# Cross-attention rotary embedding computed from pair-swapped weight copies inside one projection stage, with new job priorities, chunk split and PSUM evacuation policy

A Trainium2 kernel in raw Bass, reviewed for correctness before it was run.

## The reference

~~~python
import numpy as np
import jax
import jax.numpy as jnp
def _softmax(x, axis=-1):
    return jax.nn.softmax(x, axis=axis)
def _gelu(x):
    return jax.nn.gelu(x, approximate=True)
def _silu(x):
    return jax.nn.silu(x)
def _sigmoid(x):
    return jax.nn.sigmoid(x)
def _layernorm(x, axis=-1, eps=1e-05):
    m = jnp.mean(x, axis=axis, keepdims=True)
    v = jnp.var(x, axis=axis, keepdims=True)
    return (x - m) / jnp.sqrt(v + eps)
def _scatter_add(tgt, idx, src, axis=0):
    return tgt.at[idx].add(src)
def _segment_sum(src, seg, n):
    return jax.ops.segment_sum(src, seg, n)
kernel_name = 'mk_decoder_preln_d1_seqx_r8_994773'
def setup_inputs(seed: int=0):
    np.random.seed(seed)
    _w = jnp.asarray
    def _rec_inputs():
        import jax
        import jax.numpy as jnp
        _rk = jax.random.key(seed)
        x = -0.0002928 + 1 * jax.random.normal(jax.random.fold_in(_rk, 1), (32, 128, 128), jnp.float32)
        _lenS = 128 - jax.random.randint(jax.random.fold_in(_rk, 7), (32,), 0, max(1, 128 // 4) + 1, jnp.int32)
        _lenS2 = 128 - jax.random.randint(jax.random.fold_in(_rk, 8), (32,), 0, max(1, 128 // 4) + 1, jnp.int32)
        _ctx_1024P = jax.random.normal(jax.random.fold_in(_rk, 11), (32, 16, 128), jnp.float32)
        _ctx_1024c = jax.random.dirichlet(jax.random.fold_in(_rk, 511), 0.3 * jnp.ones((16,), jnp.float32), (32, 128))
        _ctx_1024t = jnp.einsum('bsk,bkd->bsd', _ctx_1024c, _ctx_1024P)
        _ctx_1024t = _ctx_1024t * jax.lax.rsqrt(jnp.mean(jnp.square(_ctx_1024t)) + 1e-12) * 0.953939
        ctx_1024 = -1.39393e-06 + 0.999914 * (_ctx_1024t + 0.3 * jax.random.normal(jax.random.fold_in(_rk, 611), (32, 128, 128), jnp.float32))
        return (x, ctx_1024)
    x, ctx_1024 = _rec_inputs()
    def _L0_attn_setup():
        import jax, jax.numpy as jnp
        import numpy as np
        N_HEAD = 16
        WINDOW = 128
        CAUSAL = False
        def _window_attention(x, w_in, b_in, w_out, b_out):
            B, T, D = x.shape
            H = N_HEAD
            hd = D // H
            scale = 1.0 / jnp.sqrt(jnp.float32(hd))
            qkv = jnp.einsum('btd,ed->bte', x, w_in) + b_in
            q, k, v = jnp.split(qkv, 3, axis=-1)
            q = q.reshape(B, T, H, hd).transpose(0, 2, 1, 3)
            k = k.reshape(B, T, H, hd).transpose(0, 2, 1, 3)
            v = v.reshape(B, T, H, hd).transpose(0, 2, 1, 3)
            scores = jnp.einsum('bhqd,bhkd->bhqk', q, k) * scale
            idx = jnp.arange(T)
            diff = idx[:, None] - idx[None, :]
            if CAUSAL:
                allowed = (diff >= 0) & (diff <= WINDOW)
            else:
                allowed = jnp.abs(diff) <= WINDOW
            NEG = jnp.float32(-1e+30)
            scores = jnp.where(allowed[None, None, :, :], scores, NEG)
            attn = jax.nn.softmax(scores, axis=-1)
            ctx = jnp.einsum('bhqk,bhkd->bhqd', attn, v)
            ctx = ctx.transpose(0, 2, 1, 3).reshape(B, T, D)
            out = jnp.einsum('btd,ed->bte', ctx, w_out) + b_out
            return x + out
        key = jax.random.key(seed)
        ks = jax.random.split(key, 5)
        B, T, D = (1, 512, 128)
        x = jax.random.normal(ks[0], (B, T, D), dtype=jnp.float32)
        w_in = jax.random.normal(ks[1], (3 * D, D), dtype=jnp.float32) * 0.02
        b_in = jax.random.normal(ks[2], (3 * D,), dtype=jnp.float32) * 0.02
        w_out = jax.random.normal(ks[3], (D, D), dtype=jnp.float32) * 0.02
        b_out = jax.random.normal(ks[4], (D,), dtype=jnp.float32) * 0.02
        return {'x': x, 'w_in': w_in, 'b_in': b_in, 'w_out': w_out, 'b_out': b_out}
    _L0_attn_all = _L0_attn_setup()
    _L0_attn_in = {k: v for k, v in _L0_attn_all.items() if k in ('w_in', 'b_in', 'w_out', 'b_out')}
    del _L0_attn_all
    def _L0_xattn_setup():
        import jax, jax.numpy as jnp
        import numpy as np
        B, L, DIM = (2, 256, 128)
        H, DH, W = (16, 64, 32)
        ROPE_BASE = 10000.0
        def _rope(x):
            l, d = (x.shape[1], x.shape[3])
            freqs = 1.0 / ROPE_BASE ** (jnp.arange(0, d, 2, dtype=jnp.float32) / d)
            ang = jnp.arange(l, dtype=jnp.float32)[:, None] * freqs[None, :]
            cos = jnp.cos(ang)[None, :, None, :].astype(x.dtype)
            sin = jnp.sin(ang)[None, :, None, :].astype(x.dtype)
            xe, xo = (x[..., 0::2], x[..., 1::2])
            ye = xe * cos - xo * sin
            yo = xe * sin + xo * cos
            return jnp.stack([ye, yo], axis=-1).reshape(x.shape)
        key = jax.random.key(seed)
        ks = jax.random.split(key, 7)
        sh = (B, L, DIM)
        return {'q': jax.random.normal(ks[0], sh, jnp.float32), 'k': jax.random.normal(ks[1], sh, jnp.float32), 'v': jax.random.normal(ks[2], sh, jnp.float32), 'wq': jax.random.normal(ks[3], (H * DH, DIM), jnp.float32) * 0.02, 'wk': jax.random.normal(ks[4], (H * DH, DIM), jnp.float32) * 0.02, 'wv': jax.random.normal(ks[5], (H * DH, DIM), jnp.float32) * 0.02, 'wo': jax.random.normal(ks[6], (DIM, H * DH), jnp.float32) * 0.02}
    _L0_xattn_all = _L0_xattn_setup()
    _L0_xattn_in = {k: v for k, v in _L0_xattn_all.items() if k in ('wq', 'wk', 'wv', 'wo')}
    del _L0_xattn_all
    def _L0_ffn_setup():
        import jax, jax.numpy as jnp
        import numpy as np
        B, T, C, H, E = (1, 32, 128, 256, 8)
        STD = 0.02
        key = jax.random.key(seed)
        ks = jax.random.split(key, 8)
        f32 = jnp.float32
        return {'x': jax.random.normal(ks[0], (B, T, C), f32), 'up': jax.random.normal(ks[1], (E, H, C), f32) * STD, 'gate': jax.random.normal(ks[2], (E, H, C), f32) * STD, 'down': jax.random.normal(ks[3], (E, C, H), f32) * STD, 'router': jax.random.normal(ks[4], (E, C), f32) * STD, 'w_up_s': jax.random.normal(ks[5], (H, C), f32) * STD, 'w_gate_s': jax.random.normal(ks[6], (H, C), f32) * STD, 'w_down_s': jax.random.normal(ks[7], (C, H), f32) * STD}
    _L0_ffn_all = _L0_ffn_setup()
    _L0_ffn_in = {k: v for k, v in _L0_ffn_all.items() if k in ('up', 'gate', 'down', 'router', 'w_up_s', 'w_gate_s', 'w_down_s')}
    del _L0_ffn_all
    return {'x': x, 'ctx_1024': ctx_1024, 'L0_attn_w_in': _L0_attn_in['w_in'], 'L0_attn_b_in': _L0_attn_in['b_in'], 'L0_attn_w_out': _L0_attn_in['w_out'], 'L0_attn_b_out': _L0_attn_in['b_out'], 'L0_xattn_wq': _L0_xattn_in['wq'], 'L0_xattn_wk': _L0_xattn_in['wk'], 'L0_xattn_wv': _L0_xattn_in['wv'], 'L0_xattn_wo': _L0_xattn_in['wo'], 'L0_ffn_up': _L0_ffn_in['up'], 'L0_ffn_gate': _L0_ffn_in['gate'], 'L0_ffn_down': _L0_ffn_in['down'], 'L0_ffn_router': _L0_ffn_in['router'], 'L0_ffn_w_up_s': _L0_ffn_in['w_up_s'], 'L0_ffn_w_gate_s': _L0_ffn_in['w_gate_s'], 'L0_ffn_w_down_s': _L0_ffn_in['w_down_s']}
def reference(x, ctx_1024, L0_attn_w_in, L0_attn_b_in, L0_attn_w_out, L0_attn_b_out, L0_xattn_wq, L0_xattn_wk, L0_xattn_wv, L0_xattn_wo, L0_ffn_up, L0_ffn_gate, L0_ffn_down, L0_ffn_router, L0_ffn_w_up_s, L0_ffn_w_gate_s, L0_ffn_w_down_s):
    import jax
    import jax.numpy as jnp
    def _L0_attn_ref(x, w_in, b_in, w_out, b_out):
        import jax, jax.numpy as jnp
        import numpy as np
        N_HEAD = 16
        WINDOW = 128
        CAUSAL = False
        def _window_attention(x, w_in, b_in, w_out, b_out):
            B, T, D = x.shape
            H = N_HEAD
            hd = D // H
            scale = 1.0 / jnp.sqrt(jnp.float32(hd))
            qkv = jnp.einsum('btd,ed->bte', x, w_in) + b_in
            q, k, v = jnp.split(qkv, 3, axis=-1)
            q = q.reshape(B, T, H, hd).transpose(0, 2, 1, 3)
            k = k.reshape(B, T, H, hd).transpose(0, 2, 1, 3)
            v = v.reshape(B, T, H, hd).transpose(0, 2, 1, 3)
            scores = jnp.einsum('bhqd,bhkd->bhqk', q, k) * scale
            idx = jnp.arange(T)
            diff = idx[:, None] - idx[None, :]
            if CAUSAL:
                allowed = (diff >= 0) & (diff <= WINDOW)
            else:
                allowed = jnp.abs(diff) <= WINDOW
            NEG = jnp.float32(-1e+30)
            scores = jnp.where(allowed[None, None, :, :], scores, NEG)
            attn = jax.nn.softmax(scores, axis=-1)
            ctx = jnp.einsum('bhqk,bhkd->bhqd', attn, v)
            ctx = ctx.transpose(0, 2, 1, 3).reshape(B, T, D)
            out = jnp.einsum('btd,ed->bte', ctx, w_out) + b_out
            return x + out
        return _window_attention(x, w_in, b_in, w_out, b_out)
    def _L0_xattn_ref(q, k, v, wq, wk, wv, wo):
        import jax, jax.numpy as jnp
        import numpy as np
        B, L, DIM = (2, 256, 128)
        H, DH, W = (16, 64, 32)
        ROPE_BASE = 10000.0
        def _rope(x):
            l, d = (x.shape[1], x.shape[3])
            freqs = 1.0 / ROPE_BASE ** (jnp.arange(0, d, 2, dtype=jnp.float32) / d)
            ang = jnp.arange(l, dtype=jnp.float32)[:, None] * freqs[None, :]
            cos = jnp.cos(ang)[None, :, None, :].astype(x.dtype)
            sin = jnp.sin(ang)[None, :, None, :].astype(x.dtype)
            xe, xo = (x[..., 0::2], x[..., 1::2])
            ye = xe * cos - xo * sin
            yo = xe * sin + xo * cos
            return jnp.stack([ye, yo], axis=-1).reshape(x.shape)
        b, l, _ = q.shape
        qh = (q @ wq.T).reshape(b, l, H, DH)
        kh = (k @ wk.T).reshape(b, l, H, DH)
        vh = (v @ wv.T).reshape(b, l, H, DH).transpose(0, 2, 1, 3)
        qh = _rope(qh).transpose(0, 2, 1, 3)
        kh = _rope(kh).transpose(0, 2, 1, 3)
        scores = jnp.einsum('bhqd,bhkd->bhqk', qh, kh) * DH ** (-0.5)
        i = jnp.arange(l)[:, None]
        j = jnp.arange(l)[None, :]
        window_mask = (j <= i) & (j >= i - W)
        scores = jnp.where(window_mask, scores, -1e+30)
        probs = jax.nn.softmax(scores, axis=-1)
        out = jnp.einsum('bhqk,bhkd->bhqd', probs, vh)
        out = out.transpose(0, 2, 1, 3).reshape(b, l, H * DH)
        return out @ wo.T
    def _L0_ffn_ref(x, up, gate, down, router, w_up_s, w_gate_s, w_down_s):
        import jax, jax.numpy as jnp
        import numpy as np
        B, T, C, H, E = (1, 32, 128, 256, 8)
        STD = 0.02
        b, t, c = x.shape
        x_ = x.reshape(b * t, c)
        logits = x_ @ router.T
        idx = jnp.argmax(logits, axis=-1)
        onehot = jax.nn.one_hot(idx, router.shape[0], dtype=x.dtype)
        u = jnp.einsum('bc,ehc->ebh', x_, up)
        g = jnp.einsum('bc,ehc->ebh', x_, gate)
        h = jax.nn.silu(g) * u
        ye = jnp.einsum('ebh,ech->ebc', h, down)
        y = jnp.einsum('ebc,be->bc', ye, onehot)
        ys = jax.nn.silu(x_ @ w_gate_s.T) * (x_ @ w_up_s.T) @ w_down_s.T
        return (y + ys).reshape(b, t, c)
    x = x + _L0_attn_ref(_layernorm(x, axis=-1), L0_attn_w_in, L0_attn_b_in, L0_attn_w_out, L0_attn_b_out)
    x = x + _L0_xattn_ref(_layernorm(x, axis=-1), ctx_1024, ctx_1024, L0_xattn_wq, L0_xattn_wk, L0_xattn_wv, L0_xattn_wo)
    x = x + _L0_ffn_ref(_layernorm(x, axis=-1), L0_ffn_up, L0_ffn_gate, L0_ffn_down, L0_ffn_router, L0_ffn_w_up_s, L0_ffn_w_gate_s, L0_ffn_w_down_s)
    return x
_drawn_inputs = setup_inputs
def setup_inputs(seed=0):
    import zlib
    import numpy as np
    out = dict(_drawn_inputs(seed))
    spreads = {}
    factors = {'L0_attn_w_in': 8.0,
     'L0_attn_b_in': 8.0,
     'L0_attn_w_out': 8.0,
     'L0_attn_b_out': 5.525,
     'L0_xattn_wq': 8.0,
     'L0_xattn_wk': 8.0,
     'L0_ffn_up': 8.0,
     'L0_ffn_gate': 8.0,
     'L0_ffn_down': 8.0,
     'L0_ffn_router': 8.0,
     'L0_ffn_w_up_s': 8.0,
     'L0_ffn_w_gate_s': 8.0,
     'L0_ffn_w_down_s': 8.0}
    for name, (base, spread) in spreads.items():
        noise = np.random.default_rng([zlib.crc32(name.encode()), seed]).standard_normal(out[name].shape)
        drawn = base * np.exp(spread * noise) if base else spread * noise
        out[name] = jnp.asarray(drawn.astype(out[name].dtype))
    for name, factor in factors.items():
        out[name] = (out[name] * factor).astype(out[name].dtype)
    return out
~~~

## The kernel before

This version passed the check below.

Parts that the change does not touch are left out, as marked.

~~~python
from contextlib import ExitStack
import concourse.bass as bass
from concourse import mybir
F32 = mybir.dt.float32
BF16 = mybir.dt.bfloat16
U32 = mybir.dt.uint32
ALU = mybir.AluOpType
ACT = mybir.ActivationFunctionType
AX = mybir.AxisListType
NB = 32
NH = 16
NE = 8
S_SELF = float(8.0 ** -0.5)
S_X = 0.125
CHUNKS = [20, 12]
DEPTH = 6
SINP = [0, 1, 0, 0]
LEAD = {"A": -0.7, "B1": -2.5, "B2": 0.75, "C": 0.4, "R": [-1.35, -0.2, -1.2, -1.2], "D": -2.6, "E": -2.25, "F": 1.15, "tile": 2.4, "rate": 0.425}
TILES = [n + 7 for n in CHUNKS]
NT = sum(TILES)
def on(*args, **kw):
    return args, kw
def op_activation(e, *x, **k):
    return e.activation(*x, **k)
def op_bn_aggr(e, *x, **k):
    return e.bn_aggr(*x, **k)
def op_bn_stats(e, *x, **k):
    return e.bn_stats(*x, **k)
def op_matmul(e, *x, **k):
    return e.matmul(*x, **k)
def op_max(e, *x, **k):
    return e.max(*x, **k)
def op_max_index(e, *x, **k):
# ... lines 34 to 38 left out
def op_scalar_tensor_tensor(e, *x, **k):
    return e.scalar_tensor_tensor(*x, **k)
def op_tensor_copy(e, *x, **k):
    return e.tensor_copy(*x, **k)
def op_tensor_reduce(e, *x, **k):
    return e.tensor_reduce(*x, **k)
def op_tensor_scalar(e, *x, **k):
    return e.tensor_scalar(*x, **k)
def op_tensor_tensor(e, *x, **k):
    return e.tensor_tensor(*x, **k)
def op_transpose(e, *x, **k):
    return e.transpose(*x, **k)
def op_load_expert(e, at, index_g, index_d):
    at.append(e.value_load(index_g, min_val=0, max_val=7 * 512))
    at.append(e.value_load(index_d, min_val=0, max_val=7 * 256))
def op_matmul_expert(e, out, lhsT, table, at):
    return e.matmul(out, lhsT, table[:, bass.ds(at[0], 512)], start=True, stop=True)
def op_matmul_expert2(e, out, lhs, table, at):
    e.matmul(out, lhs[:, 0, :], table[:, bass.ds(at[1], 128)], start=True, stop=False)
    return e.matmul(out, lhs[:, 1, :], table[:, bass.ds(at[1] + 128, 128)], start=False, stop=True)
def op_dma_start(e, *x):
    return e.dma_start(*x)
def op_scatter(e, out, index, in_):
    return e.indirect_dma_start(out=out, out_offset=bass.IndirectOffsetOnAxis(ap=index, axis=0), in_=in_,
                                in_offset=None)
def op_gather(e, out, in_, index):
    return e.indirect_dma_start(out=out, out_offset=None, in_=in_,
# ... lines 66 to 91 left out
DMA_NS = 2400
# ... lines 93 to 103 left out
class Queue:
    def __init__(self, sem, cost, lag):
        self.sem, self.n, self.ops, self.seen, self.cost, self.lag, self.clock = sem, 0, [], {}, cost, lag, 0
    def wait(self, *toks):
        for t in toks:
# ... lines 109 to 114 left out
            if self.seen.get(id(sem), 0) < val:
                self.seen[id(sem)] = val
                self.ops.append(lambda e, sem=sem, val=val: e.wait_ge(sem, val))
    def do(self, fn, what, *toks, sig=True):
        self.wait(*toks)
        self.clock = max(self.clock, when(toks)) + self.cost(fn, *what)
# ... lines 121 to 123 left out
        self.n += 1
        self.ops.append(lambda e: fn(e, *what[0], **what[1]).then_inc(self.sem, 1))
        return (self.sem, self.n, self.clock + self.lag)
    def dma(self, stream, out, in_, *toks):
        return self.dma_by(op_dma_start, stream, on(out, in_), *toks)
    def dma_by(self, fn, stream, what, *toks):
        self.wait(*toks)
        stream[1] += 16
        self.clock = max(self.clock, when(toks)) + (450 if fn is op_dma_start else 1000)
        self.ops.append(lambda e: fn(e, *what[0]).then_inc(stream[0], 16))
        return (stream[0], stream[1], self.clock + DMA_NS)
class Slot:
# ... lines 136 to 140 left out
class Ring:
# ... lines 142 to 150 left out
    def take(self):
        s = self.next()
        assert s, f"all buffers are held: {self.slots[0].ap}"
        self.at = (s.i + 1) % len(self.slots)
        s.held = True
        return s, s.free
class Banks(Ring):
    def next(self):
        return min((s for s in self.slots if not s.held), key=lambda s: when(s.free), default=None)
def build(nc, A):
    ctx = ExitStack()
    with ctx:
        def sb(name, shape, dt=F32):
            return ctx.enter_context(nc.sbuf_tensor(name, shape, dt))
        def sem(name):
            return ctx.enter_context(nc.semaphore(name))
        def stream(name):
            return [sem(name), 0]
        pe, dve, act, pool, sp = (Queue(sem(f"q_{n}"), cost, lag) for n, cost, lag in (
            ("pe", pe_ns, 200), ("dve", dve_ns, 140), ("act", act_ns, 180), ("pool", pool_ns, 90), ("sp", None, 0)))
        P = ctx.enter_context(nc.psum_tensor("P", [128, 8, 512], F32))
        bank = [P[:, k, :] for k in range(8)]
        ps = Banks(bank)
        ident = sb("ident", [128, 128])
        identb = sb("identb", [128, 128], BF16)
        cos = sb("cos", [128, 128])
        sin = sb("sin", [128, 128])
        mask = sb("mask", [128, 128], BF16)
        iota = sb("iota", [128, 8])
        zero = sb("zero", [128, 128])
        upper = sb("upper", [128, 128], BF16)
        ones = sb("ones", [128, 128], BF16)
        tri = sb("tri", [128, 8, 8])
        steps = sb("steps", [128, 32])
        OH = sb("OH", [128, NB, NE], BF16)
        pos = sb("pos", [128, NB], U32)
        exg = sb("exg", [128, NT], U32)
        exd = sb("exd", [128, NT], U32)
        nhalf = sb("nhalf", [128, 1])
        bqk = sb("bqk", [128, 2])
        bv = sb("bv", [128, 128])
        bo = sb("bo", [128, 128])
        winT = sb("winT", [128, 384])
        woutT = sb("woutT", [128, 128])
        wqT = sb("wqT", [128, 8, 128])
        wkT = sb("wkT", [128, 8, 128])
        wvT = sb("wvT", [128, 8, 128])
        woT = sb("woT", [128, 8, 128])
        rtT = sb("rtT", [128, 8])
        wgu = sb("wgu", [128, NE + 1, 512])
        wd = sb("wd", [128, NE + 1, 2, 128])
        xsum = sb("xsum", [128, NB, 128])
        stage = Ring([xsum[:, 8 * i:8 * i + 8, :] for i in range(4)])
        def staged(parts):
            s, free = stage.take()
            st = stage_stream[(stage.at - 1) % 4]
            for dst, src in parts:
                t = sp.dma(st, dst(s.ap), src, *free)
            return s, t
        stage_stream = [stream(f"d_st{i}") for i in range(4)]
        d_c = stream("d_c")
        for dst, src in ((ident, A["ident"]), (cos, A["cos"]), (sin, A["sin"]), (iota, A["iota"]),
                         (bqk, A["bqk"]), (bv, A["bvb"]),
                         (bo, A["bob"]), (steps, A["steps"]), (tri[:, :, :].rearrange("p a b -> p (a b)"), A["tri"])):
            t_c = sp.dma(d_c, dst[:, :], src)
        t_z = pool.do(op_memset, on(zero[:, :], 0.0))
        t_on = pool.do(op_memset, on(ones[:, :], 1.0))
        d_zero = stream("d_zero")
        t_idb = dve.do(op_tensor_copy, on(identb[:, :], ident[:, :]), t_c)
        t_nh = pool.do(op_memset, on(nhalf[:, :], -0.5))
        maskf, free = stage.take()
        st = stage_stream[(stage.at - 1) % 4]
        t = sp.dma(st, maskf.ap[:, 0, :], A["mask"])
        t_mask = dve.do(op_tensor_copy, on(mask[:, :], maskf.ap[:, 0, :]), t)
        maskf.release(t_mask)
        upf, free = stage.take()
        st = stage_stream[(stage.at - 1) % 4]
        t = sp.dma(st, upf.ap[:, 0, :], A["upper"])
        t_up = dve.do(op_tensor_copy, on(upper[:, :], upf.ap[:, 0, :]), t)
        upf.release(t_up)
        def evac(out, in_, *toks):
            if dve.clock <= act.clock:
                return dve.do(op_tensor_copy, on(out, in_), *toks)
            return act.do(op_activation, on(out, in_, ACT.Copy), *toks)
        def turn(s, t, n, outs, rows=128):
            done = []
            for b0 in range(0, n, 4):
                k = min(4, n - b0)
                p, pf = ps.take()
                for j in range(k):
                    tt = pe.do(op_transpose, on(p.ap[:, j * 128:j * 128 + rows],
                                                          s.ap[0:rows, b0 + j, :], ident[0:rows, 0:rows]),
                               t, t_c, *pf, sig=(j == k - 1))
                    pf = []
                ts = []
                for o, i in outs(b0, k, p.ap):
                    if ts:
                        ts = [dve.do(op_tensor_copy, on(o, i), tt, ts)]
                    else:
                        ts = [evac(o, i, tt)]
                p.release(*ts)
                done += ts
                last = tt
            s.release(last)
            return done
        def v3(ap, k):
            return ap[:, 0:k * 128].rearrange("p (a n) -> p a n", a=k)
        W = {}
        def setup_a():
            s, t = staged([(lambda a: a[:, 0:3, :], A["L0_attn_w_in"].rearrange("(a p) d -> p a d", p=128)),
                           (lambda a: a[:, 3, :], A["L0_attn_w_out"])])
            W["a"] = turn(s, t, 4, lambda b0, k, p: [
                (winT[:, 0:256].rearrange("p (j d h) -> p j h d", j=2, d=8),
                 p[:, 0:256].rearrange("p (j h d) -> p j h d", j=2, d=8)),
                (winT[:, 256:384], p[:, 256:384]), (woutT[:, :], p[:, 384:512])])
            yield [ps]
            for name, dst in (("L0_xattn_wk", wkT), ("L0_xattn_wq", wqT)):
                src = A[name].rearrange("(t h f e) d -> h e f t d", t=8, h=2, e=2)
                s, t = staged([(lambda a, q=2 * h + e: a[32 * q:32 * q + 32, :, :], src[h, e])
                               for h in range(2) for e in range(2)])
                W[name] = turn(s, t, 8, lambda b0, k, p, dst=dst: [(dst[:, b0:b0 + 4, :], v3(p, 4))])
                yield [ps]
            s, t = staged([(lambda a: a[:, :, :], A["L0_xattn_wv"].rearrange("(t p) d -> p t d", p=128))])
            W["wv"] = turn(s, t, 8, lambda b0, k, p: [(wvT[:, b0:b0 + 4, :], v3(p, 4))])
            yield [ps]
            s, t = staged([(lambda a: a[:, :, :], A["L0_xattn_wo"].rearrange("o (t p) -> o t p", p=128))])
            W["wo"] = turn(s, t, 8, lambda b0, k, p: [(woT[:, b0:b0 + 4, :], v3(p, 4))])
            yield [ps]
        def setup_f():
            s, t = staged([(lambda a: a[0:8, 0, :], A["L0_ffn_router"])])
            W["rt"] = turn(s, t, 1, lambda b0, k, p: [(rtT[:, :], p[:, 0:8])], rows=8)
            yield [ps]
            W["f"] = []
            for half in range(2):
                for q, name in ((0, "L0_ffn_gate"), (1, "L0_ffn_up")):
                    src = A[name][4 * half:4 * half + 4].rearrange("e (t p) c -> p (e t) c", p=128)
                    s, t = staged([(lambda a: a[:, :, :], src)])
                    W["f"] += turn(s, t, 8, lambda b0, k, p, q=q, half=half: [
                        (wgu[:, 4 * half + b0 // 2:4 * half + b0 // 2 + 2, 256 * q:256 * q + 256],
                         p[:, :].rearrange("p (e n) -> p e n", e=2))])
                    yield [ps]
                src = A["L0_ffn_down"][4 * half:4 * half + 4].rearrange("e c (t h) -> c e t h", t=2)
                s, t = staged([(lambda a: a[:, :, :].rearrange("p (e t) h -> p e t h", t=2), src)])
                W["f"] += turn(s, t, 8, lambda b0, k, p, half=half: [
                    (wd[:, 4 * half + b0 // 2:4 * half + b0 // 2 + 2, :, :].rearrange("p e t n -> p (e t) n"), v3(p, 4))])
                yield [ps]
            s, t = staged([(lambda a: a[:, 0:2, :], A["L0_ffn_w_gate_s"].rearrange("(t p) c -> p t c", p=128)),
                           (lambda a: a[:, 2:4, :], A["L0_ffn_w_up_s"].rearrange("(t p) c -> p t c", p=128)),
                           (lambda a: a[:, 4:6, :], A["L0_ffn_w_down_s"].rearrange("c (t h) -> c t h", t=2))])
            def outs(b0, k, p):
                if b0 == 0:
                    return [(wgu[:, NE, :], p[:, :])]
                return [(wd[:, NE, :, :], v3(p, 2))]
            W["f"] += turn(s, t, 6, outs)
            yield ()
        xs = Ring([sb(f"x{i}", [128, 128]) for i in range(3)])
        d_x = [stream(f"d_x{i}") for i in range(3)]
        cs = Ring([sb(f"cx{i}", [128, 128]) for i in range(2)])
        d_cx = [stream(f"d_cx{i}") for i in range(2)]
        xab = Ring([sb(f"xab{i}", [128, 128]) for i in range(5)])
# ... lines 311 to 319 left out
        vpad = Ring([sb(f"vpad{i}", [128, NH, 32]) for i in range(3)])
        QS = Ring([sb(f"QS{i}", [75, NH, 128], BF16) for i in range(3)])
        KS = [sb(f"KS{i}", [75, NH, 128], BF16) for i in range(3)]
        nm = Ring([sb(f"nm{i}", [128, 3, NH], BF16) for i in range(2)])
        nmf = [sb(f"nmf{i}", [128, 2, NH]) for i in range(2)]
        nmT = [sb(f"nmT{i}", [48, 128], BF16) for i in range(2)]
        PS = Ring([sb(f"PS{i}", [128, 4, 128]) for i in range(4)])
        oT = Ring([sb(f"oT{i}", [128, 512]) for i in range(2)])
        rs = Ring([sb(f"rs{i}", [128, NH]) for i in range(2)])
        cn = Ring([sb(f"cn{i}", [128, 128]) for i in range(2)])
        cnT = Ring([sb(f"cnT{i}", [128, 128]) for i in range(2)])
        x1 = Ring([sb(f"xi{i}", [128, 128]) for i in range(5)])
        lnr = Ring([sb(f"lnr{i}", [128, 128]) for i in range(3)])
        cT = Ring([sb(f"cT{i}", [128, 128]) for i in range(3)])
        cxT = Ring([sb(f"cxT{i}", [128, 128]) for i in range(2)])
        t12 = Ring([sb(f"t12_{i}", [128, 4, 128]) for i in range(4)])
        rot = Ring([sb(f"rot{i}", [128, 2, 8, 128]) for i in range(2)])
        V = Ring([sb(f"V{i}", [128, NH, 64]) for i in range(2)])
        mxs = Ring([sb(f"mxs{i}", [128, 16]) for i in range(2)])
        mx = Ring([sb(f"mx{i}", [128, 16]) for i in range(8)])
        PX = Ring([sb(f"PX{i}", [128, 4, 128]) for i in range(3)])
        PT = Ring([sb(f"PT{i}", [128, 4, 128]) for i in range(3)])
        oX = Ring([sb(f"oX{i}", [128, 4, 128]) for i in range(2)])
        erow = Ring([sb(f"er{i}", [128, 128]) for i in range(3)])
        d_er = [stream(f"d_er{i}") for i in range(3)]
        ers = Ring([sb(f"ers{i}", [128, 128]) for i in range(3)])
        d_ers = [stream(f"d_ers{i}") for i in range(3)]
        d_sc = [stream(f"d_sc{i}") for i in range(3)]
        xst = Ring([sb(f"xst{i}", [128, 128]) for i in range(3)])
        d_xst = [stream(f"d_xst{i}") for i in range(3)]
        yst = Ring([sb(f"yst{i}", [128, 128]) for i in range(3)])
# ... lines 351 to 368 left out
        for s in vpad.slots:
            a = dve.do(op_memset, on(s.ap[:, :, :], 0.0))
            t_vp.append(dve.do(op_memset, on(s.ap[:, :, 8:9], 1.0), a))
        t_ks = [dve.do(op_memset, on(k[:, :, :], 1.0)) for k in KS]
        t_ks = t_ks[-1]
# ... lines 374 to 378 left out
        def norm(x_ap, out, *toks):
# ... lines 380 to 389 left out
            return a
        def transp(src, dst, toks, ring):
            p, pf = ring.take()
            a = pe.do(op_transpose, on(p.ap[:, 0:128], src, ident[:, :]), *toks, *pf)
# ... lines 394 to 397 left out
        ST = {}
        passed = set()
        def stage_a(b):
# ... lines 401 to 446 left out
            K = KS[i]
            Z = A["z_qk"]
# ... lines 449 to 457 left out
        def stage_b1(b):
# ... lines 459 to 479 left out
            a = dve.do(op_tensor_copy, on(n.ap[:, 0, :], f[:, 0, :]), a)
            a = dve.do(op_tensor_tensor, on(f[:, 1, :], f[:, 0, :], n.ap[:, 0, :], ALU.subtract), a)
            a = dve.do(op_tensor_copy, on(n.ap[:, 1, :], f[:, 1, :]), a)
            a = dve.do(op_tensor_tensor, on(n.ap[:, 2, :], f[:, 1, :], n.ap[:, 1, :], ALU.subtract), a)
            yield [a, ps]
            p, pf = ps.take()
            pb = p.ap[0:48, 0:64].bitcast(BF16)
            a = pe.do(op_transpose, on(pb, n.ap[:, :, :].rearrange("p a h -> p (a h)"), identb[:, :]),
                      a, t_idb, *pf)
            c = act.do(op_activation, on(nmT[b % 2][:, :], pb, ACT.Copy), a, ST.get(("nmT", b % 2)))
            p.release(c)
            n.release(a)
            t = sp.dma(d_zn[b % 2], A["z_nm"][b], nmT[b % 2][:, :], c)
            tn = sp.dma(d_nm[b % 2], Q.ap[72:75, :, :], A["z_nm"][b].rearrange("(j h) t -> j h t", j=3), t)
            ST["nmT", b % 2] = t
            ST["B1", b] = tn
        def stage_b2(b):
            xa, t2, vp, tv, Q, K, td = ST["A", b]
            tn = ST["B1", b]
            yield [tn, ps]
            prev = []
            for g in range(4):
                p, pf = ps.take()
                for c in range(4):
                    h = 4 * g + c
                    t = pe.do(op_matmul, on(p.ap[:, c * 128:c * 128 + 128], K[0:75, h, :], Q.ap[0:75, h, :],
                                            start=True, stop=True), tn, *pf, sig=(c == 3))
                if g == 3:
                    Q.release(t)
                yield t
                s, sf = PS.take()
                te = act.do(op_activation, on(s.ap[:, :, :].rearrange("p h q -> p (h q)"), p.ap, ACT.Exp,
                                              scale=S_SELF), t, *sf)
                p.release(te)
                prev.append((s, te))
                yield [te, ps] if g == 3 else [ps]
            o, of = ps.take()
            for g in range(4):
                s, te = prev[g]
                for c in range(4):
                    h = 4 * g + c
                    tp = pe.do(op_matmul, on(o.ap[32 * c:32 * c + 32, g * 128:(g + 1) * 128], vp.ap[:, h, :],
                                             s.ap[:, c, :], start=True, stop=True), te, tv, *of, sig=(c == 3))
                s.release(tp)
            vp.release(tp)
            ot, otf = oT.take()
            c = evac(ot.ap[:, :], o.ap, tp, *otf)
            o.release(c)
            passed.add(("b2", b))
            yield [c, ps]
            p, pf = ps.take()
            for g in range(4):
                t = pe.do(op_transpose, on(p.ap[:, g * 128:g * 128 + 128], ot.ap[:, g * 128:g * 128 + 128],
                                                     ident[:, :]), c, *pf, sig=(g == 3))
                pf = []
            ot.release(t)
            pv = p.ap.rearrange("p (h d) -> p h d", h=NH)
            r, rf = rs.take()
            a = dve.do(op_reciprocal, on(r.ap[:, :].rearrange("p (h a) -> p h a", a=1), pv[:, :, 8:9]), t, *rf)
            n, nf = cn.take()
            a = dve.do(op_tensor_tensor, on(n.ap[:, :].rearrange("p (h d) -> p h d", h=NH), pv[:, :, 0:8],
                                                 r.ap[:, :].rearrange("p (h a) -> p h a", a=1).to_broadcast([128, NH, 8]),
                                                 ALU.mult), a, *nf)
            p.release(a)
            r.release(a)
            yield [a, ps]
            nt, ntf = cnT.take()
            tp, c = transp(n.ap[:, :], (nt.ap[:, :], ntf), [a], ps)
            n.release(tp)
            yield [c, ps]
            p, pf = ps.take()
            t = pe.do(op_matmul, on(p.ap[:, 0:128], nt.ap[:, :], woutT[:, :], start=True, stop=True), c, *pf)
            nt.release(t)
            x, xf = x1.take()
            a = dve.do(op_tensor_tensor, on(x.ap[:, :], p.ap[:, 0:128], xa.ap[:, :], ALU.add), t, t2, *xf)
            p.release(a)
            xa.release(a)
            yield a
            l, lf = lnr.take()
            tl = yield from norm(x.ap[:, :], (l.ap[:, :], lf), a)
            yield [tl, ps]
            ct, cf = cT.take()
            tp, c = transp(l.ap[:, :], (ct.ap[:, :], cf), [tl], ps)
            l.release(tp)
            ST["B", b] = (x, a, ct, c)
        def stage_c(b):
            if b + 1 < NB:
                load(b + 1, "c", cs, d_cx, "ctx_1024")
            cx, tcx = loads["c", b]
            yield [tcx, ps]
            xt, xf = cxT.take()
            tp, tk = transp(cx.ap[:, :], (xt.ap[:, :], xf), [tcx, t_c], ps)
            cx.release(tp)
            yield [tk, ps]
            ST["cx", b] = (xt, tk)
            v, vf = V.take()
            tv = []
            for half in range(2):
                p, pf = ps.take()
                t = pe.do(op_matmul, on(p.ap, xt.ap[:, :],
                                             wvT[:, 4 * half:4 * half + 4, :].rearrange("p a n -> p (a n)"),
                                             start=True, stop=True), tk, W["wv"], *pf)
                yield t
                c = evac(v.ap[:, 8 * half:8 * half + 8, :].rearrange("p h d -> p (h d)"), p.ap, t, *vf)
                p.release(c)
                tv.append(c)
                yield [ps]
            ST["C", b] = (v, tv, t)
        def stage_r(i):
            b, j, half = i // 4, 1 - i % 4 // 2, i % 2
            if j:
                src, ts = ST["cx", b]
                w, name = wkT, "L0_xattn_wk"
            else:
                _, _, src, ts = ST["B", b]
                w, name = wqT, "L0_xattn_wq"
            yield [ts, ps, rot] if i % 4 == 0 else [ts, ps]
            if i % 4 == 0:
                ST["rot", b] = (*rot.take(), [])
            R, Rf, tr = ST["rot", b]
            p, pf = ps.take()
            for c in range(4):
                t = pe.do(op_matmul, on(p.ap[:, c * 128:c * 128 + 128], w[:, 4 * half + c, :],
                                        src.ap[:, :], start=True, stop=True),
                          ts, W[name], *pf, sig=(c == 3))
            if half == 1:
                src.release(t, ST["C", b][2] if j else None)
            passed.add(("r", i))
            yield t
            r = R.ap[:, j, 4 * half:4 * half + 4, :]
            a1 = dve.do(op_tensor_tensor, on(
                r, p.ap.rearrange("p (c t) -> p c t", c=4),
                cos[:, :].rearrange("p (a t) -> p a t", a=1).to_broadcast([128, 4, 128]), ALU.mult), t, *Rf)
            yield [a1, t12]
            T, Tf = t12.take()
            for q in range(4):
                u = q ^ 1
                t = act.do(op_activation, on(T.ap[32 * q:32 * q + 32, :, :].rearrange("p c t -> p (c t)"),
                                             p.ap[32 * u:32 * u + 32, :], ACT.Copy), t, a1, *Tf, sig=(q == 3))
            p.release(t)
            yield t
            t = (pool if SINP[i % 4] else dve).do(op_tensor_tensor, on(
                T.ap[:, :, :], T.ap[:, :, :],
                sin[:, :].rearrange("p (a t) -> p a t", a=1).to_broadcast([128, 4, 128]), ALU.mult), t)
            yield t
            t = pool.do(op_tensor_tensor, on(r, r, T.ap[:, :, :], ALU.add), t)
            T.release(t)
            tr.append(t)
        def stage_d(b):
            v, tv, _ = ST["C", b]
            R, _, tr = ST["rot", b]
            x, tx1, _, _ = ST["B", b]
            yield [tr, ps]
            m, mf = mx.take()
            nb, nbf = mx.take()
            sm, smf = mx.take()
            ri, rif = mx.take()
            hist = {}
            outs = []
            for g in range(7):
                if g < 4:
                    p, pf = ps.take()
                    pe.do(op_matmul, on(p.ap.rearrange("p (c k) -> p c k", c=4), identb[:, :],
                                        mask[:, :].rearrange("p (a k) -> p a k", a=1).to_broadcast([128, 4, 128]),
                                        start=True, stop=False,
                                        skip_group_check=True), t_idb, t_mask, *pf, sig=False)
                    for c in range(4):
                        q = 4 * (g // 2) + c
                        lo = 64 * (g % 2)
                        t = pe.do(op_matmul, on(p.ap[:, c * 128:c * 128 + 128], R.ap[lo:lo + 64, 0, q, :],
                                                R.ap[lo:lo + 64, 1, q, :], start=False, stop=(c == 3),
                                                skip_group_check=True), tr, sig=(c == 3))
                    if g == 3:
                        R.release(t)
                yield [t, ps, oX] if g in (4, 6) else t
                if g < 4:
                    t = dve.do(op_tensor_reduce, on(m.ap[:, 4 * g:4 * g + 4],
                                                    p.ap.rearrange("p (h k) -> p h k", h=4), AX.X, ALU.max), t, *mf)
                    t = dve.do(op_tensor_scalar, on(nb.ap[:, 4 * g:4 * g + 4], m.ap[:, 4 * g:4 * g + 4], -S_X, None,
                                                    ALU.mult), t, *nbf)
                if 3 <= g and (g - 3) % 2:
                    k = g - 3
                    o, of = ps.take()
                    for c in range(4):
                        for u in range(2):
                            pt, to = hist[k - 1 + u]
                            h = 4 * (k - 1) + 2 * c + u
                            tp = pe.do(op_matmul, on(o.ap[64 * u:64 * u + 64, c * 128:c * 128 + 128], v.ap[:, h, :],
                                                     pt.ap[:, c, :], start=True, stop=True), to, tv, *of,
                                       sig=(c == 3 and u == 1))
                    hist[k][0].release(tp)
                    hist[k - 1][0].release(tp)
                    ox, oxf = oX.take()
                    to = evac(ox.ap[:, :, :].rearrange("p h q -> p (h q)"), o.ap, tp, *oxf)
                    o.release(to)
                    outs.append((ox, to))
# ... lines 676 to 727 left out
        def stage_e(b):
# ... lines 729 to 739 left out
            ST["E", b] = (y, a, et, c)
        def gated(p, T, Tf, H, Hf, t):
            t = act.do(op_activation, on(T.ap[:, 0, :], p.ap[:, 0:256], ACT.Tanh, scale=0.5), t, *Tf)
            t = dve.do(op_scalar_tensor_tensor, on(out=T.ap[:, 1, :], in0=T.ap[:, 0, :], scalar=1.0,
# ... lines 744 to 750 left out
        def stage_f(b):
# ... lines 752 to 756 left out
            U = lgu[b % 2]
# ... lines 758 to 785 left out
        def dispatch(k):
# ... lines 787 to 846 left out
            ST["pos", k] = d
        def tile(k, j):
            r0 = 128 * (j - sum(TILES[:k]))
            yield [xst]
# ... lines 851 to 872 left out
            G, Gf = hT.take()
            t = evac(G.ap[:, :, :].rearrange("p a n -> p (a n)"), p.ap[:, 0:256], t, *Gf)
            p.release(t)
            yield [t, ps, yst]
# ... lines 877 to 880 left out
            i = y.i
            t = evac(y.ap[:, :], p.ap[:, 0:128], t, *yf)
            p.release(t)
            t = sp.dma(d_yst[i], A["z_ys"][k][r0:r0 + 128, :], y.ap[:, :], t)
            y.release(t)
            ST.setdefault(("ys", k), []).append(t)
        def collect(k):
            b0, n = sum(CHUNKS[:k]), CHUNKS[k]
            got = []
            for b in range(b0, b0 + n + 2):
                if b < b0 + n:
                    yield [yg, ST["ys", k][-3:]]
                    y, yf = yg.take()
                    got.append((b, y, pool.dma_by(op_gather, d_yg[y.i], on(y.ap[:, :], A["z_ys"][k], pos[:, b:b + 1]),
                                                  ST["pos", k], ST["ys", k][-3:], *yf)))
                if b >= b0 + 2:
                    c, y, t = got.pop(0)
                    yield t
                    o, of = xo.take()
                    a = dve.do(op_tensor_tensor, on(o.ap[:, :], y.ap[:, :], xsum[:, c, :], ALU.add), t, ST["F", c],
                               *of)
                    y.release(a)
                    o.release(sp.dma(d_o[o.i], A["out"][c], o.ap[:, :], a))
        def run(g):
            for _ in g:
                pass
        load(0, "x", xs, d_x, "x")
        run(setup_a())
        load(0, "c", cs, d_cx, "ctx_1024")
        for k, n in enumerate(TILES):
            t_zero = sp.dma(d_zero, A["z_xs"][k].rearrange("(j p) d -> p j d", p=128),
                            zero[:, :].rearrange("p (a d) -> p a d", a=1).to_broadcast([128, n, 128]), t_z)
        jobs = {("setup", 0): (0, setup_f, (), [])}
        for b in range(NB):
            jobs["A", b] = (b + LEAD["A"], stage_a, (b,), [("a", b - 1), ("b2", b - 3)])
            jobs["B1", b] = (b + LEAD["B1"], stage_b1, (b,), [("A", b), ("B1", b - 1)])
            jobs["B2", b] = (b + LEAD["B2"], stage_b2, (b,), [("B1", b), ("b2", b - 1), ("R", 4 * b - 9), ("D", b - 4)])
            jobs["C", b] = (b + LEAD["C"], stage_c, (b,), [("C", b - 1), ("r", 4 * b - 7), ("D", b - 2)])
            for i in range(4):
                jobs["R", 4 * b + i] = (b + LEAD["R"][i], stage_r, (4 * b + i,),
                                        [("B2" if i > 1 else "C", b), ("r", 4 * b + i - 1), ("d", b - 2)])
            jobs["D", b] = (b + LEAD["D"], stage_d, (b,), [("C", b), *(("R", 4 * b + i) for i in range(4)), ("d", b - 1),
                                                           ("setup", 0)])
            jobs["E", b] = (b + LEAD["E"], stage_e, (b,), [("D", b), ("E", b - 1), ("F", b - 2)])
            jobs["F", b] = (b + LEAD["F"], stage_f, (b,), [("E", b), ("F", b - 1)])
        for k, n in enumerate(CHUNKS):
            b0, t0, T = sum(CHUNKS[:k]), sum(TILES[:k]), TILES[k]
            jobs["dispatch", k] = (b0 + n, dispatch, (k,), [("F", b0 + n - 1), ("collect", k - 1)])
            for j in range(T):
                jobs["tile", t0 + j] = (b0 + n + LEAD["tile"] + LEAD["rate"] * j, tile, (k, t0 + j),
                                        [("dispatch", k), ("tile", t0 + j - DEPTH)])
            jobs["collect", k] = (b0 + n + 12, collect, (k,), [("tile", t0 + T - 1 - u) for u in range(DEPTH)])
        todo, live = list(jobs), []
        while todo or live:
            for j in list(todo):
                prio, f, args, before = jobs[j]
                if all(q[1] < 0 or q in passed for q in before):
                    live.append([(), prio, j, f(*args)])
                    todo.remove(j)
            live.sort(key=lambda v: (max(when([v[0]]) - pe.clock, 0), v[1], v[2]))
            v = live[0]
            assert when([v[0]]) < 1e9, [u[2] for u in live]
            try:
                v[0] = next(v[3])
            except StopIteration:
                live.pop(0)
                passed.add(v[2])
        for st in d_o:
            sp.wait((st[0], st[1], 0))
        block = ctx.enter_context(nc.Block())
        for name, q in (("sync", sp), ("tensor", pe), ("vector", dve), ("scalar", act), ("gpsimd", pool)):
            def body(eng, q=q):
                for op in q.ops:
# ... lines 954 to 956 left out
_INS = ['x', 'ctx_1024', 'L0_attn_w_in', 'L0_attn_b_in', 'L0_attn_w_out', 'L0_attn_b_out', 'L0_xattn_wq',
        'L0_xattn_wk', 'L0_xattn_wv', 'L0_xattn_wo', 'L0_ffn_up', 'L0_ffn_gate', 'L0_ffn_down', 'L0_ffn_router',
        'L0_ffn_w_up_s', 'L0_ffn_w_gate_s', 'L0_ffn_w_down_s']
def kernel(**inputs):
# ... lines 961 to 964 left out
    freqs = (f(1.0) / f(10000.0) ** (np.arange(0, 64, 2, dtype=f) / f(64))).astype(f)
    ang = np.arange(128, dtype=f)[:, None] * freqs[None, :]
    c, s = np.cos(ang).astype(f).T, np.sin(ang).astype(f).T
    i, j = np.arange(128)[:, None], np.arange(128)[None, :]
    band = np.where((j <= i) & (j >= i - 32), f(0), f(-1e30)).astype(f)
# ... lines 970 to 974 left out
    arrays["iota"] = np.tile(np.arange(8, dtype=f), (128, 1))
    arrays["steps"] = np.tile(np.arange(32, dtype=f) * f(128), (128, 1))
    arrays["tri"] = np.tile(np.tril(np.ones((8, 8), f), -1).reshape(1, 64), (128, 1))
# ... lines 978 to 983 left out
    A = {n: nc.dram_tensor(f"in_{n}", a.shape, mybir.dt.from_np(a.dtype), kind="ExternalInput").ap()
         for n, a in arrays.items()}
    A["out"] = nc.dram_tensor("out_0", (32, 128, 128), F32, kind="ExternalOutput").ap()
    A["z_qk"] = nc.dram_tensor("z_qk", (32, 2, 3, 128, 128), BF16, kind="Internal").ap()
    A["z_nm"] = nc.dram_tensor("z_nm", (32, 48, 128), BF16, kind="Internal").ap()
    A["z_e"] = nc.dram_tensor("z_e", (32, 128, 128), F32, kind="Internal").ap()
    A["z_xs"] = [nc.dram_tensor(f"z_xs{i}", (n * 128, 128), F32, kind="Internal").ap() for i, n in enumerate(TILES)]
    A["z_ys"] = [nc.dram_tensor(f"z_ys{i}", (n * 128, 128), F32, kind="Internal").ap() for i, n in enumerate(TILES)]
# ... lines 992 to 995 left out
~~~

## The change

The rotary step for cross-attention Q and K now gets its pair-swapped operand from the TensorEngine: `wqJ` and `wkJ` hold the projection weights with even and odd rows exchanged. VectorE multiplies the two products by `cos` and `sin`, and GpSimd adds them. This removes the four partition-shifting ScalarE copies and folds `stage_r` back into `stage_c`. Evacuations alternate between VectorE and ScalarE through `flip`. The chunk sizes, tile depth and priorities are set to suit the new job graph.

~~~diff
--- before.py
+++ after.py
@@ -11,12 +11,11 @@
 NH = 16
 NE = 8
 S_SELF = float(8.0 ** -0.5)
 S_X = 0.125
-CHUNKS = [20, 12]
-DEPTH = 6
-SINP = [0, 1, 0, 0]
-LEAD = {"A": -0.7, "B1": -2.5, "B2": 0.75, "C": 0.4, "R": [-1.35, -0.2, -1.2, -1.2], "D": -2.6, "E": -2.25, "F": 1.15, "tile": 2.4, "rate": 0.425}
+CHUNKS = [19, 13]
+DEPTH = 4
+LEAD = {"A": 1.3, "B1": -2.55, "B2": -1, "C": -1.2, "D": 0, "E": 0.15, "F": 0, "tile": 2.4, "rate": 0.51}
 TILES = [n + 7 for n in CHUNKS]
 NT = sum(TILES)
 def on(*args, **kw):
     return args, kw
@@ -192,9 +191,11 @@
         bo = sb("bo", [128, 128])
         winT = sb("winT", [128, 384])
         woutT = sb("woutT", [128, 128])
         wqT = sb("wqT", [128, 8, 128])
+        wqJ = sb("wqJ", [128, 8, 128])
         wkT = sb("wkT", [128, 8, 128])
+        wkJ = sb("wkJ", [128, 8, 128])
         wvT = sb("wvT", [128, 8, 128])
         woT = sb("woT", [128, 8, 128])
         rtT = sb("rtT", [128, 8])
         wgu = sb("wgu", [128, NE + 1, 512])
@@ -227,10 +228,12 @@
         st = stage_stream[(stage.at - 1) % 4]
         t = sp.dma(st, upf.ap[:, 0, :], A["upper"])
         t_up = dve.do(op_tensor_copy, on(upper[:, :], upf.ap[:, 0, :]), t)
         upf.release(t_up)
+        flip = [0]
         def evac(out, in_, *toks):
-            if dve.clock <= act.clock:
+            flip[0] ^= 1
+            if flip[0]:
                 return dve.do(op_tensor_copy, on(out, in_), *toks)
             return act.do(op_activation, on(out, in_, ACT.Copy), *toks)
         def turn(s, t, n, outs, rows=128):
             done = []
@@ -242,13 +245,12 @@
                                                           s.ap[0:rows, b0 + j, :], ident[0:rows, 0:rows]),
                                t, t_c, *pf, sig=(j == k - 1))
                     pf = []
                 ts = []
-                for o, i in outs(b0, k, p.ap):
-                    if ts:
-                        ts = [dve.do(op_tensor_copy, on(o, i), tt, ts)]
-                    else:
-                        ts = [evac(o, i, tt)]
+                for n_, (o, i) in enumerate(outs(b0, k, p.ap)):
+                    if n_:
+                        flip[0] ^= 1
+                    ts.append(evac(o, i, tt))
                 p.release(*ts)
                 done += ts
                 last = tt
             s.release(last)
@@ -263,13 +265,20 @@
                 (winT[:, 0:256].rearrange("p (j d h) -> p j h d", j=2, d=8),
                  p[:, 0:256].rearrange("p (j h d) -> p j h d", j=2, d=8)),
                 (winT[:, 256:384], p[:, 256:384]), (woutT[:, :], p[:, 384:512])])
             yield [ps]
-            for name, dst in (("L0_xattn_wk", wkT), ("L0_xattn_wq", wqT)):
+            for name, dst, dj in (("L0_xattn_wk", wkT, wkJ), ("L0_xattn_wq", wqT, wqJ)):
                 src = A[name].rearrange("(t h f e) d -> h e f t d", t=8, h=2, e=2)
                 s, t = staged([(lambda a, q=2 * h + e: a[32 * q:32 * q + 32, :, :], src[h, e])
                                for h in range(2) for e in range(2)])
-                W[name] = turn(s, t, 8, lambda b0, k, p, dst=dst: [(dst[:, b0:b0 + 4, :], v3(p, 4))])
+                def outs(b0, k, p, dst=dst, dj=dj):
+                    pv = v3(p, 4)
+                    o = [(dst[:, b0:b0 + 4, :], pv)]
+                    for q in range(2):
+                        o.append((dj[:, b0:b0 + 4, :].rearrange("p t (h e f) -> p t h e f", h=2, e=2)[:, :, :, q, :],
+                                  pv.rearrange("p t (h e f) -> p t h e f", h=2, e=2)[:, :, :, 1 - q, :]))
+                    return o
+                W[name] = turn(s, t, 8, outs)
                 yield [ps]
             s, t = staged([(lambda a: a[:, :, :], A["L0_xattn_wv"].rearrange("(t p) d -> p t d", p=128))])
             W["wv"] = turn(s, t, 8, lambda b0, k, p: [(wvT[:, b0:b0 + 4, :], v3(p, 4))])
             yield [ps]
@@ -331,9 +340,9 @@
         x1 = Ring([sb(f"xi{i}", [128, 128]) for i in range(5)])
         lnr = Ring([sb(f"lnr{i}", [128, 128]) for i in range(3)])
         cT = Ring([sb(f"cT{i}", [128, 128]) for i in range(3)])
         cxT = Ring([sb(f"cxT{i}", [128, 128]) for i in range(2)])
-        t12 = Ring([sb(f"t12_{i}", [128, 4, 128]) for i in range(4)])
+        t12 = Ring([sb(f"t12_{i}", [128, 4, 128]) for i in range(2)])
         rot = Ring([sb(f"rot{i}", [128, 2, 8, 128]) for i in range(2)])
         V = Ring([sb(f"V{i}", [128, NH, 64]) for i in range(2)])
         mxs = Ring([sb(f"mxs{i}", [128, 16]) for i in range(2)])
         mx = Ring([sb(f"mx{i}", [128, 16]) for i in range(8)])
@@ -522,9 +531,9 @@
                                              s.ap[:, c, :], start=True, stop=True), te, tv, *of, sig=(c == 3))
                 s.release(tp)
             vp.release(tp)
             ot, otf = oT.take()
-            c = evac(ot.ap[:, :], o.ap, tp, *otf)
+            c = act.do(op_activation, on(ot.ap[:, :], o.ap, ACT.Copy), tp, *otf)
             o.release(c)
             passed.add(("b2", b))
             yield [c, ps]
             p, pf = ps.take()
@@ -570,65 +579,53 @@
             xt, xf = cxT.take()
             tp, tk = transp(cx.ap[:, :], (xt.ap[:, :], xf), [tcx, t_c], ps)
             cx.release(tp)
             yield [tk, ps]
-            ST["cx", b] = (xt, tk)
+            R, Rf = rot.take()
+            x, a, ct, tq = ST["B", b]
+            tr = []
+            for j, src, ts, w, wj, name in ((1, xt, tk, wkT, wkJ, "L0_xattn_wk"), (0, ct, tq, wqT, wqJ, "L0_xattn_wq")):
+                for half in range(2):
+                    T, Tf = t12.take()
+                    for m, (ww, tab) in enumerate(((w, cos), (wj, sin))):
+                        p, pf = ps.take()
+                        for c in range(4):
+                            t = pe.do(op_matmul, on(p.ap[:, c * 128:c * 128 + 128], ww[:, 4 * half + c, :],
+                                                              src.ap[:, :], start=True, stop=True),
+                                      ts, W[name], *pf, sig=(c == 3))
+                            pf = []
+                        t_pe = t
+                        yield t
+                        t = dve.do(op_tensor_tensor, on(
+                            T.ap[:, :, :] if m else R.ap[:, j, 4 * half:4 * half + 4, :],
+                            p.ap.rearrange("p (c t) -> p c t", c=4),
+                            tab[:, :].rearrange("p (a t) -> p a t", a=1).to_broadcast([128, 4, 128]), ALU.mult),
+                            t, *Tf, *Rf)
+                        p.release(t)
+                        yield [ps]
+                    t = pool.do(op_tensor_tensor, on(R.ap[:, j, 4 * half:4 * half + 4, :],
+                                                   R.ap[:, j, 4 * half:4 * half + 4, :], T.ap[:, :, :], ALU.add), t)
+                    T.release(t)
+                    tr.append(t)
+                if j == 0:
+                    ct.release(t_pe)
             v, vf = V.take()
             tv = []
             for half in range(2):
                 p, pf = ps.take()
                 t = pe.do(op_matmul, on(p.ap, xt.ap[:, :],
                                              wvT[:, 4 * half:4 * half + 4, :].rearrange("p a n -> p (a n)"),
-                                             start=True, stop=True), tk, W["wv"], *pf)
+                                             start=True, stop=True), W["wv"], *pf)
                 yield t
-                c = evac(v.ap[:, 8 * half:8 * half + 8, :].rearrange("p h d -> p (h d)"), p.ap, t, *vf)
+                c = act.do(op_activation, on(v.ap[:, 8 * half:8 * half + 8, :].rearrange("p h d -> p (h d)"),
+                                                  p.ap, ACT.Copy), t, *vf)
                 p.release(c)
                 tv.append(c)
                 yield [ps]
-            ST["C", b] = (v, tv, t)
-        def stage_r(i):
-            b, j, half = i // 4, 1 - i % 4 // 2, i % 2
-            if j:
-                src, ts = ST["cx", b]
-                w, name = wkT, "L0_xattn_wk"
-            else:
-                _, _, src, ts = ST["B", b]
-                w, name = wqT, "L0_xattn_wq"
-            yield [ts, ps, rot] if i % 4 == 0 else [ts, ps]
-            if i % 4 == 0:
-                ST["rot", b] = (*rot.take(), [])
-            R, Rf, tr = ST["rot", b]
-            p, pf = ps.take()
-            for c in range(4):
-                t = pe.do(op_matmul, on(p.ap[:, c * 128:c * 128 + 128], w[:, 4 * half + c, :],
-                                        src.ap[:, :], start=True, stop=True),
-                          ts, W[name], *pf, sig=(c == 3))
-            if half == 1:
-                src.release(t, ST["C", b][2] if j else None)
-            passed.add(("r", i))
-            yield t
-            r = R.ap[:, j, 4 * half:4 * half + 4, :]
-            a1 = dve.do(op_tensor_tensor, on(
-                r, p.ap.rearrange("p (c t) -> p c t", c=4),
-                cos[:, :].rearrange("p (a t) -> p a t", a=1).to_broadcast([128, 4, 128]), ALU.mult), t, *Rf)
-            yield [a1, t12]
-            T, Tf = t12.take()
-            for q in range(4):
-                u = q ^ 1
-                t = act.do(op_activation, on(T.ap[32 * q:32 * q + 32, :, :].rearrange("p c t -> p (c t)"),
-                                             p.ap[32 * u:32 * u + 32, :], ACT.Copy), t, a1, *Tf, sig=(q == 3))
-            p.release(t)
-            yield t
-            t = (pool if SINP[i % 4] else dve).do(op_tensor_tensor, on(
-                T.ap[:, :, :], T.ap[:, :, :],
-                sin[:, :].rearrange("p (a t) -> p a t", a=1).to_broadcast([128, 4, 128]), ALU.mult), t)
-            yield t
-            t = pool.do(op_tensor_tensor, on(r, r, T.ap[:, :, :], ALU.add), t)
-            T.release(t)
-            tr.append(t)
+            xt.release(t)
+            ST["C", b] = (R, tr, v, tv)
         def stage_d(b):
-            v, tv, _ = ST["C", b]
-            R, _, tr = ST["rot", b]
+            R, tr, v, tv = ST["C", b]
             x, tx1, _, _ = ST["B", b]
             yield [tr, ps]
             m, mf = mx.take()
             nb, nbf = mx.take()
@@ -913,15 +910,11 @@
         jobs = {("setup", 0): (0, setup_f, (), [])}
         for b in range(NB):
             jobs["A", b] = (b + LEAD["A"], stage_a, (b,), [("a", b - 1), ("b2", b - 3)])
             jobs["B1", b] = (b + LEAD["B1"], stage_b1, (b,), [("A", b), ("B1", b - 1)])
-            jobs["B2", b] = (b + LEAD["B2"], stage_b2, (b,), [("B1", b), ("b2", b - 1), ("R", 4 * b - 9), ("D", b - 4)])
-            jobs["C", b] = (b + LEAD["C"], stage_c, (b,), [("C", b - 1), ("r", 4 * b - 7), ("D", b - 2)])
-            for i in range(4):
-                jobs["R", 4 * b + i] = (b + LEAD["R"][i], stage_r, (4 * b + i,),
-                                        [("B2" if i > 1 else "C", b), ("r", 4 * b + i - 1), ("d", b - 2)])
-            jobs["D", b] = (b + LEAD["D"], stage_d, (b,), [("C", b), *(("R", 4 * b + i) for i in range(4)), ("d", b - 1),
-                                                           ("setup", 0)])
+            jobs["B2", b] = (b + LEAD["B2"], stage_b2, (b,), [("B1", b), ("b2", b - 1), ("C", b - 3), ("D", b - 4)])
+            jobs["C", b] = (b + LEAD["C"], stage_c, (b,), [("B2", b), ("C", b - 1), ("D", b - 2)])
+            jobs["D", b] = (b + LEAD["D"], stage_d, (b,), [("C", b), ("d", b - 1), ("setup", 0)])
             jobs["E", b] = (b + LEAD["E"], stage_e, (b,), [("D", b), ("E", b - 1), ("F", b - 2)])
             jobs["F", b] = (b + LEAD["F"], stage_f, (b,), [("E", b), ("F", b - 1)])
         for k, n in enumerate(CHUNKS):
             b0, t0, T = sum(CHUNKS[:k]), sum(TILES[:k]), TILES[k]
~~~

## The check

The check is the build for the chip, then a run in the instruction-level simulator with its race detector on. The run must end, and the outputs must be finite and agree with the reference within bounds. The ways it can end:

A. it passes
B. a data race: two accesses to the same memory (SBUF, PSUM or DRAM) that nothing orders, a PSUM bank conflict among them
C. a semaphore race: a wait that different increments can meet, or an increment or clear that is not ordered with a wait and can change what the wait sees
D. deadlock or hang: instructions wait on each other for ever, whether the build finds the cycle, the simulator stops, or the run times out
E. NaN or inf turns up in an output or on the way
F. wrong values: finite, but they differ from the reference by more than the check allows
G. a read of memory that was never written or still holds another tile's data, or an access out of bounds
H. the build refuses the kernel: no space, an operand or instruction that the hardware rules do not allow, or a check of the builder such as low-precision accumulation
I. the chip stops the program with an error

## The review, before the run

**Rotary layout.** The staged rows sit at `32*q` with q = 2h+e, so a transposed column is (h, e, f). `dj[..., q, :]` takes `pv[..., 1 - q, :]`, which swaps e within each head. The removed ScalarE copies did the same with `u = q ^ 1`, and the same `sin` table follows. Signs and values match the old path, so the numerics should not move. Both halves of `wqJ` and `wkJ` are written for all eight t.

**PSUM banks in `turn`.** Three evacuations now read one bank with no wait between them. The Trainium skill's PSUM page says two engines on one bank and quadrant collide, even when both only read. For every item after the first, `if n_: flip[0] ^= 1` cancels the toggle inside `evac`. All three therefore run on one engine: the first bank all on VectorE, the next all on ScalarE. `ts.append` keeps every token, so `p.release(*ts)` and `W[name]` cover all three reads.

**PSUM banks in `stage_c`.** Each projection bank is written by PE and read by one engine: VectorE for Q/K, ScalarE for V. Every `ps.take()` directly follows a yield that includes `ps`, with at most a pool op or another ring's take between them. One bank is held at a time. GpSimd touches only SBUF.

**`t12`, cut to two slots.** Nothing yields on this ring, and `take` asserts when every slot is held. C(b) requires C(b-1) finished, and each T is released before the next half takes one, so one slot at most is held. VectorE's write waits on `*Tf`, the token of the GpSimd add that last read T.

**`rot` and `V`, two slots.** C(b) requires D(b-2), so only block b-1 can still hold a slot. VectorE waits on `*Rf`, which is D's PE token, and PE had already waited on `tr`. The add waits on the second multiply; the first is earlier in the same VectorE queue.

**`cT`, `cxT`, `x1`.** B2(b) needs C(b-3), so `cT` holds at most blocks b, b-1 and b-2 in three slots. `ct.release(t_pe)` uses the last Q matmul. `xt.release(t)` uses the last V matmul, which follows the K matmuls in PE order. `x1` peaks at four of five through `("D", b - 4)`.

**Dropped wait.** The V matmul lists `W["wv"]` and `*pf`, without `tk`. The K matmuls earlier in the same PE queue waited on `tk`, so the ordering holds.

**Job graph.** No `R` or `r` prerequisite remains. B2→C→D and the back edges C(b-3), D(b-4), D(b-2) form no cycle. Each emitted wait names a token produced earlier in emission order, so engines cannot wait in a circle. `mx` needs four per D with at most two D live, which fits eight.

**Chunks and depth.** 19+13 blocks give `TILES` of 26 and 20; the total stays 46, so `exg` and `exd` keep their size. n+7 tiles still bound eight experts' rounding. The last four tiles imply the rest under the `DEPTH` chain. A smaller depth eases the tile rings.

**Semaphores.** `d_nm[b % 2]` is a stream where B1(b+2) might issue before B2(b) has waited. The graph permitted this before the change too. A(b+2) now has priority b+3.3 against b-1 for B2(b), so overtaking is less likely.

**Space.** The two new tables add 8 KiB per partition and the smaller `t12` returns 4 KiB. Visible tensors sum to about 182 KiB. The skill's SBUF page gives about 208 KiB usable, leaving roughly 26 KiB for the rings not shown. Refusal needs those rings to fall between about 26 and 30 KiB.

The place deserving least trust is this SBUF margin, followed by asserts in rings taken without a yield (`cn`, `cnT`, `rs`) under the new priorities. At most three B2 jobs are live, and the oldest has the best priority.

Chances: A 81%, B 4%, C 3%, D 2%, E 1%, F 3%, G 1%, H 5%, I 0%.

Forecast: A

## The result

The version passed the check.

## Why

The run ended without a race, a refused build or a wrong value. No variant with a part left out was run, so each slip named below is reasoned from the code and marked not run.

**Several readers of one bank in `turn`.** For `wkT`/`wkJ` and `wqT`/`wqJ`, `outs` returns three copies out of one PSUM bank, and no wait orders them against each other. What keeps them on one engine is `if n_: flip[0] ^= 1` before `ts.append(evac(o, i, tt))`. Starting from 0, the first call sets `flip` to 1 and picks VectorE. For the second item it goes to 0, and `evac` brings it back to 1, so VectorE again. The next bank goes wholly to ScalarE. Without the compensating toggle, the copies would alternate engines on one bank, which the review's collision rule forbids even for reads (not run). `p.release(*ts)` then makes PE wait for all three copies.

**Swapped weights.** Within each h, the e = q columns of `dj` take the e = `1 - q` columns of the transposed weights. That is the partner `u = q ^ 1` of the removed ScalarE copies, so the unchanged `sin` table still applies. Writing `q` in place of `1 - q` would make `wqJ` equal to `wqT` and give finite wrong values (not run).

**`R` and `T` across VectorE and GpSimd.** VectorE writes `R` with `cos`, then `T` with `sin`. The GpSimd add waits on `t` of the second multiply, and the first sits earlier in the same VectorE queue. `T.release(t)` follows the add, so the slot's next writer, waiting on `*Tf`, waits for GpSimd to finish reading. Released before the add, `T` would carry only VectorE's own token, and a later multiply could overwrite it under the add (not run). A reused `R` is guarded by `*Rf`, the PE token from `R.release(t)` in `stage_d`.

**Ring capacity.** `take` asserts when no slot is free, and the new `stage_c` does not yield on `rot`, `t12` or `V`. C(b) lists `("C", b - 1)` and `("D", b - 2)`, so only block b-1 can hold an older `rot` slot. Each `T` is released before the next is taken. For `cT`, `("C", b - 3)` in B2's list limits the holders to b, b-1 and b-2, which is all three slots. Left with only `("D", b - 4)`, a fourth holder would be permitted, and the assert could stop the build (not run).

**V matmul without `tk`.** The K matmuls on the same PE queue waited on `tk` earlier. `seen` emits no second wait for a value already reached, so dropping the token costs no ordering.

**Space and sizes.** The printed tensors come to about 182 KiB per partition. The build succeeded, so the unprinted ones fit. `TILES` becomes 26 and 20, `NT` stays 46, and 26 stays within the 32 columns of `steps`.

**Not settled.** The pass does not show whether the job graph alone keeps B1(b+2)'s DMA on `d_nm[b % 2]` behind B2(b)'s wait, or the schedule happens to. The same holds for `cn` and `cnT`, each two slots with up to three B2 jobs live. The code of the omitted lines and any gain in speed are not shown either.

## On a chip

The pass was in a simulator and says nothing about speed, nor about real DMA timing on shared streams such as `d_nm`. The Trainium skill's page "DMA: Bandwidth & Descriptors" reports that a wait on a semaphore shared by two DMAs in flight can pass before the first has fully landed; whether that overlap ever arises here is not shown. No chip run is shown.

## The review in hindsight

The review was right, and two steps decided it. It traced `flip` through the extra toggle instead of assuming that an alternating evacuator must split one bank between engines. It also checked several rings taken without a yield against the job prerequisites, counting holders for `rot`, `t12`, `cT` and `mx`.

Its 5% for a refused build was reasonable. The sum of about 182 KiB holds against the printed tensors, and the remainder lay in lines that are left out.

Two places were closed by likelihood rather than by a line. For `d_nm` it argued that overtaking was "less likely" under the new priorities. For `cn`, `cnT` and `rs` it relied on "the oldest has the best priority", yet the sort key compares readiness before priority. `rs` could have been closed outright, since it is taken and released with no yield between. `cn` and `cnT` are held across a yield, and the graph alone does not bound them to two. None of this changed the forecast.

## What to carry to other kernels

When an evacuation helper picks its engine by alternating, find every place that reads one PSUM bank more than once and trace the toggle there, because two engines reading one bank and quadrant at the same time collide. When stages are merged or rings shrunk, recount the holders of each ring from the job prerequisites, above all where a slot is taken without a yield on that ring. Before a wait is dropped, check that what it ordered needs no wait or is still ordered, for instance because an earlier instruction on the same queue already waits for that token.
